# A change to a kernel

A Trainium2 kernel in Tile for eight cores. Each change is traced through the code before it is run; then its result is given, and at the end why.

## The inputs

From the reference program:

~~~python
kernel_name = 'mk_prb_d2_jaxref_r8_932597'
~~~

The reference program's inputs, by name, type and shape, before any split over the cores:

~~~text
L0_attn_x: bfloat16 [2, 1024, 512]
L0_attn_Wq: bfloat16 [512, 512]
L0_attn_bq: bfloat16 [512]
L0_attn_Wk: bfloat16 [512, 16]
L0_attn_bk: bfloat16 [16]
L0_attn_Wv: bfloat16 [512, 16]
L0_attn_bv: bfloat16 [16]
L0_attn_Wo: bfloat16 [512, 512]
L0_attn_bo: bfloat16 [512]
L0_ffn_w_gate_up: bfloat16 [2752, 512]
L0_ffn_w_down: bfloat16 [512, 1376]
L1_attn_Wq: bfloat16 [512, 512]
L1_attn_Wk: bfloat16 [512, 128]
L1_attn_Wv: bfloat16 [512, 128]
L1_attn_Wo: bfloat16 [512, 512]
L1_ffn_W_base: bfloat16 [512, 512]
L1_ffn_b_base: bfloat16 [512]
L1_ffn_W_router: bfloat16 [8, 512]
L1_ffn_lora_A: bfloat16 [8, 16, 512]
L1_ffn_lora_B: bfloat16 [8, 512, 16]
~~~

## The kernel

This version passes the check below. Parts that the changes do not touch are left out, as marked.

~~~python
import numpy as np
from concourse import bass, mybir
BF = mybir.dt.bfloat16
F32 = mybir.dt.float32
U32 = mybir.dt.uint32
ACT = mybir.ActivationFunctionType
OP = mybir.AluOpType
EPS = 1e-5
WGU = 4 * 344
WMI = 4 * 81
WDN = 12 * 64
WLB = 64
WTOT = WGU + WMI + WDN + WLB
OM = WGU
OD = WGU + WMI
OL = WGU + WMI + WDN
KV0 = 256 + 34
KV1 = 128 + 136
def input_shard_spec():
    s = ("core_a", "core_b", "hbm")
    return {
        "L0_ffn_w_gate_up": (s, None),
        "L0_ffn_w_down": (s, None),
        "L1_ffn_W_base": (s, None),
        "L1_ffn_W_router": (s, None),
        "L1_ffn_lora_A": (s, None, None),
        "L1_ffn_lora_B": (None, s, None),
    }
def _rope_tables():
    inv = 1.0 / 10000.0 ** (np.arange(0, 16, 2, dtype=np.float32) / np.float32(16))
    ang = np.arange(1024, dtype=np.float32)[:, None] * inv[None, :].astype(np.float32)
    cos, sin = np.cos(ang).astype(np.float32), np.sin(ang).astype(np.float32)
    r = np.arange(128)
    pair = (r % 16) // 2
    c = cos[:, pair].T
    s = sin[:, pair].T * np.where(r % 2 == 0, 1.0, -1.0)[:, None]
    both = np.stack([c, s]).astype(np.float32)
    return np.ascontiguousarray(both.reshape(2, 128, 8, 128).transpose(2, 1, 0, 3))
def _perm():
    p = np.zeros((128, 128), np.float32)
    r = np.arange(128)
    p[r, r ^ 1] = 1.0
    return p
def _fallback_tables():
    q = 128.0 * np.arange(8, dtype=np.float32)[:, None, None] + np.arange(128, dtype=np.float32)[None, :, None]
    rel = q - 128.0 * np.arange(8, dtype=np.float32)[None, None, :]
    return np.ascontiguousarray(rel), np.tile(np.arange(128, dtype=np.float32), (128, 1))
def _core_table():
    t = np.zeros((8, 128, 8), np.float32)
    r = np.arange(128)
    for pid in range(8):
        j = pid % 4
        for k in range(1, 4):
            t[pid, :, k - 1] = 1.0 if (j + k) % 4 > j else 0.0
            t[pid, :, k + 2] = 1.0 - t[pid, 0, k - 1]
        t[pid, :, 6] = (r // 16) % 2 == 0
        t[pid, :, 7] = (r // 16) % 2 == 1
    return t
def kernel(tc, ins, outs):
# ... lines 60 to 64 left out
    with ExitStack() as es:
        pool = es.enter_context(tc.sbuf_pool(name="main", bufs=1))
        work = es.enter_context(tc.sbuf_pool(name="work", bufs=2))
# ... lines 68 to 72 left out
        def T(name, shape, dt=BF):
            return pool.tile(list(shape), dt, name=name)
# ... lines 75 to 94 left out
        sems = cc.sems
        def bcast(k, dst, src):
            cc.remote_dma_broadcast_einops(dst, src, remote_sem=sems[k], repeat="R p f -> S p R f")
            cc.wait_inc(sems[k], 16, acquire=[dst])
        ps = nc.sync.partition_id()
        offB = nc.sync.snap((ps + (ps & 4)) * 128)
# ... lines 101 to 109 left out
        wps = psS3.tile([128, 1536], F32, name="s3")
# ... lines 111 to 113 left out
        for c in range(2):
            nc.sync.dma_start(out=xs[c][:], in_=x[bass.ds(offs[c], 128), :])
        def ld(name, shape, src, eng=None, dt=BF):
            t = T(name, shape, dt)
            (eng or nc.sync).dma_start(out=t[:], in_=src)
            return t
        def row(name, src, n, eng=None):
            return ld(name, [128, n], src[:].unsqueeze(0).to_broadcast([128, n]), eng)
        wk = ld("wk", [128, 4, 16], ins["L0_attn_Wk"][:].rearrange("(k p) n -> p k n", p=128), nc.scalar)
# ... lines 123 to 146 left out
        wo1 = T("wo1", [128, 4, 512])
# ... lines 148 to 172 left out
        ident = T("ident", [128, 128])
# ... lines 174 to 199 left out
        kv1s = [T("kv1sB", [128, KV1]), T("kv1sA", [128, KV1])]
        for c in range(2):
            nc.gpsimd.memset(kv1s[c][:, 128:264], 1.0)
        def misc(shape, dt=F32):
            return psM.tile(shape, dt, name="misc")
        def ln_stats(src):
            st = work.tile([128, 6], F32, name="bnst")
            nc.vector.bn_stats(st[:], src)
            mv = work.tile([128, 2], F32, name="bnmv")
            nc.vector.bn_aggr(mv[:], st[:])
            ve = work.tile([128, 1], F32, name="bnve")
            nc.vector.tensor_scalar(out=ve[:], in0=mv[:, 1:2], scalar1=EPS, scalar2=None, op0=OP.add)
            rs = work.tile([128, 1], F32, name="bnrs")
            nc.gpsimd.tensor_tensor(out=rs[:], in0=ve[:], in1=mhalf[:], op=OP.pow)
            return mv, rs
        def ln_apply(src, mr):
            xn = work.tile([128, 512], BF, name="xn")
            nc.vector.tensor_scalar(
                out=xn[:], in0=src, scalar1=mr[0][:, 0:1], scalar2=mr[1][:, 0:1], op0=OP.subtract, op1=OP.mult
            )
            return xn
        def ln_T(xn, tp):
            for k in range(4):
                nc.tensor.transpose(tp[:, k, :], xn[:, 128 * k : 128 * k + 128], ident[:])
        xnT = T("xnT", [128, 4, 2, 128])
        Q0 = [T("Q0B", [128, 2, 4, 128]), T("Q0A", [128, 2, 4, 128])]
        kvp = psA.tile([128, 512], F32, name="acc")
        def k0():
            xa = [xnT[:, k].rearrange("p c n -> p (c n)") for k in range(4)]
            for k in range(4):
                nc.tensor.matmul(kvp[:, 0:256], lhsT=wkr[:, k], rhs=xa[k], start=(k == 0), stop=False)
            nc.tensor.matmul(kvp[:, 0:256], lhsT=bkr[:], rhs=inv[:], start=False, stop=True)
# ... lines 232 to 245 left out
        def q0_mm(c, qp, ct, o=0):
            for k in range(4):
                nc.tensor.matmul(qp[:, ct - o, :], lhsT=wq[:, k, 128 * ct : 128 * ct + 128], rhs=xnT[:, k, c], start=(k == 0), stop=False)
            nc.tensor.matmul(qp[:, ct - o, :], lhsT=bq[:, 128 * ct : 128 * ct + 128], rhs=inv[:, 0:128], start=False, stop=True)
        def q0_ev(c, qp):
            for a in range(2):
                nc.vector.tensor_scalar(
                    out=Q0[c][:, a], in0=qp[:], scalar1=ctab[:, 6 + a : 7 + a], scalar2=None, op0=OP.mult
                )
# ... lines 255 to 260 left out
        gps = [psS3.tile([128, 688], BF, name="s3"), psS2.tile([128, 688], BF, name="s2")]
        def wt_gu(kk):
            tp = gps[kk][:].rearrange("p (a b) -> p a b", a=2)
            for kl in range(2):
                k = 2 * kk + kl
                for t, sz in ((0, 128), (1, 128), (2, 88)):
                    nc.tensor.transpose(
                        tp[:, kl, 128 * t : 128 * t + sz], st_gu[0:sz, t, 128 * k : 128 * k + 128], ident[0:sz, 0:sz]
                    )
            nc.scalar.activation(wsend[:, 688 * kk : 688 * kk + 688], gps[kk][:], ACT.Copy)
        def wt_m():
            tp = misc([128, 4, 82], BF)
            for k in range(4):
                nc.tensor.transpose(tp[:, k, 0:81], st_m[:, 128 * k : 128 * k + 128], ident[0:81, 0:81])
            nc.vector.tensor_copy(wsendm[:, 0:WMI].rearrange("p (k c) -> p k c", k=4), tp[:, :, 0:81])
# ... lines 276 to 291 left out
        def wt_lb():
            tp = misc([128, 64], BF)
            nc.tensor.transpose(tp[:], st_lb[:].rearrange("p e r -> p (e r)"), ident[0:64, 0:64])
            nc.vector.tensor_copy(wsendm[:, WMI : WMI + WLB], tp[:])
            bcast(9, every_m[:], wsendm[:])
# ... lines 297 to 321 left out
        def gu_w(R, t, sz, k):
            if k == 0:
                return every_g0[:, R, 128 * t : 128 * t + sz]
            return every_g1[:, R, 344 * (k - 1) + 128 * t : 344 * (k - 1) + 128 * t + sz]
        def mi_w(k, c0, c1):
            return every_m[:, :, 81 * k + c0 : 81 * k + c1]
        hT = T("hT", [128, 12, 2, 128])
        def ffn_tile(idx):
# ... lines 330 to 332 left out
            def mm(u):
                fp = misc([128, 256])
                for k in range(4):
                    nc.tensor.matmul(
                        fp[0:sz], lhsT=gu_w(R + 4 * u, t, sz, k), rhs=xnT[:, k].rearrange("p c n -> p (c n)"),
                        start=(k == 0), stop=(k == 3),
                    )
                return fp
            def p0():
                g = mm(0)
                th = work.tile([128, 256], F32, name="th")
                nc.scalar.activation(th[0:sz], g[0:sz], ACT.Tanh, scale=0.5)
                box["g"], box["th"] = g, th
            def p1():
                g, th = box["g"], box["th"]
                t1 = work.tile([128, 256], F32, name="t1")
                nc.vector.scalar_tensor_tensor(out=t1[0:sz], in0=th[0:sz], scalar=1.0, in1=g[0:sz], op0=OP.add, op1=OP.mult)
                u = mm(1)
                nc.vector.tensor_tensor(out=hT[0:sz, idx].rearrange("p c n -> p (c n)"), in0=t1[0:sz], in1=u[0:sz], op=OP.mult)
            return [p0, p1]
        okt = T("okt", [128, 12, 16], F32)
        nc.gpsimd.memset(okt[:], 1.0)
        nphase = [0]
        class Stream:
            def __init__(self):
                self.q = []
                self.cols = 0
                self.slot = 0
                self.lag = []
                self.fill = []
                self.ncap = 0
                self.warm = {}
                self.warm2 = {}
                self.late_ends = False
                self.pre = None
            def cap(self):
                return 1536 if self.ncap % 2 == 0 else 1024
            def tile(self):
                if self.pre is None:
                    if self.cap() == 1536:
                        self.pre = psS3.tile([128, 1536], F32, name="s3")
                    else:
                        self.pre = psS2.tile([128, 1024], F32, name="s2")
                return self.pre
            def prewarm(self, k):
                t = self.tile()
                for _ in range(k):
                    nc.tensor.matmul(t[:, 0:512], lhsT=inv[:, 0:128], rhs=warm[:], start=True, stop=True)
            def add(self, u):
                self.q.append(u)
                self.cols += u["cols"]
                if self.cols >= self.cap():
                    self.emit()
            def emit(self):
                if not self.q:
                    return
                us, n, cap = self.q, self.cols, self.cap()
                self.q, self.cols = [], 0
                s = self.tile()
                self.pre = None
                self.ncap += 1
                for _ in range(self.warm.get(self.slot, 0)):
                    nc.tensor.matmul(s[:, 0:512], lhsT=inv[:, 0:128], rhs=warm[:], start=True, stop=True)
                o = 0
                for u in us:
                    i = u["i"]
                    nc.tensor.matmul(
                        s[:, o : o + u["cols"]], lhsT=u["k"]()[32 * i : 32 * i + 32, :], rhs=u["q"]()[32 * i : 32 * i + 32],
                        start=(o % 512 == 0), stop=True, tile_position=(32 * i, 0), skip_group_check=True,
                    )
                    u["o"] = o
                    o += u["cols"]
                o = 0
                while o < len(us):
                    if us[o].get("mask"):
                        e = o
                        while e < len(us) and us[e].get("mask") and us[e]["o"] // 512 == us[o]["o"] // 512:
                            e += 1
                        a0, a1 = us[o]["o"], us[e - 1]["o"] + us[e - 1]["cols"]
                        nc.tensor.matmul(
                            s[:, a0:a1], lhsT=ident[:], rhs=tri[:, 0 : a1 - a0], start=False, stop=True, skip_group_check=True
                        )
                        o = e
                    else:
                        o += 1
                p = ppool.tile([128, 1536], BF, name="p")
                nc.scalar.activation(p[:, 0:n], s[:, 0:n], ACT.Exp, scale=0.25)
                self.lag.append((us, p))
                if len(self.lag) > 2:
                    self.flush()
                self.run_fill()
                if self.warm2.get(self.slot, 0):
                    d = misc([128, 512])
                for _ in range(self.warm2.get(self.slot, 0)):
                    nc.tensor.matmul(d[:], lhsT=inv[:, 0:128], rhs=warm[:], start=True, stop=True)
                self.slot += 1
            def later(self, k, f):
                self.fill.append((self.slot + k, f))
            def run_fill(self):
                self.fill.sort(key=lambda e: e[0])
                while self.fill and self.fill[0][0] <= self.slot:
                    self.fill.pop(0)[1]()
# ... lines 435 to 452 left out
            def finish(self, u):
                for acc, dst, v in u["av"]:
                    for (lft, fn) in list(acc["ends"]):
                        if acc["left"] <= lft:
                            acc["ends"].remove((lft, fn))
                            fn(acc.get())
            def drain(self):
                self.emit()
                while self.lag:
                    self.flush()
                    self.slot += 1
                    self.run_fill()
                while self.fill:
                    self.fill.pop(0)[1]()
        class Acc(dict):
            def __init__(self, left):
                super().__init__(left=left, first=True, ends=[], t=None)
            def get(self):
                if self["t"] is None:
                    self["t"] = psA.tile([128, 16, 17], F32, name="acc")
                return self["t"]
        def dst_h(t, h):
            return t[:, h, :]
        def dst_a(t, h):
            return t[:, 2 * h + 1, :]
        def dst_2(t, h):
            return t[:].rearrange("p h d -> p (h d)")[:, 34 * h : 34 * h + 34]
        st = Stream()
        def normalize(acc, dst, ni, ncol):
            nh = ni * ncol
            r = work.tile([128, 16], F32, name="rden")
            nc.vector.reciprocal(r[:, 0:nh], acc[:, :, 16])
            nc.vector.tensor_tensor(
                out=dst, in0=acc[:, :, 0:16].rearrange("p (i c) d -> p i c d", c=ncol),
                in1=r[:, 0:nh].rearrange("p (i c) -> p i c", c=ncol).unsqueeze(3).to_broadcast([128, ni, ncol, 16]), op=OP.mult,
            )
            nc.vector.tensor_tensor(out=okt[:, nphase[0], 0:nh], in0=acc[:, :, 16], in1=r[:, 0:nh], op=OP.max)
            nphase[0] += 1
        def acc_out(t):
            u = work.tile([128, 16, 17], F32, name="accS")
            nc.vector.tensor_copy(u[:], t[:])
            return u
        kvl0 = T("kvl0", [128, 3, KV0])
        def recv_kv0(t):
            nc.vector.tensor_copy(kvl0[:, t - 1, :], every_kv0[:, bass.ds(partner[t], 1), :].rearrange("p o f -> p (o f)"))
        o0 = [T("o0B", [128, 512]), T("o0A", [128, 512])]
        def phase0(c, a, on_end):
            acc = Acc(32)
            def end(t):
                if (c, a) != (1, 1):
                    t = acc_out(t)
                normalize(t, o0[c][:, 256 * a : 256 * a + 256].rearrange("p (c i d) -> p i c d", c=4, i=4), 4, 4)
                on_end(c, a)
# ... lines 506 to 519 left out
        Q1 = T("Q1", [128, 2, 2, 4, 128])
# ... lines 521 to 523 left out
        def prep_w1():
            nc.gpsimd.tensor_tensor(out=x1[0][:], in0=xs[0][:], in1=bo[:], op=OP.add)
            nc.gpsimd.tensor_copy(perm[:], permf[:])
            vq = wq1r[:].rearrange("p k (g c d) -> p k c g d", g=8, c=4)
            for k in range(4):
                for ct in range(4):
                    nc.gpsimd.tensor_copy(wq1[:, k, ct].rearrange("p (g d) -> p g d", g=8), vq[:, k, ct])
        def z_begin(c):
            zt[c] = misc([128, 512])
            if c == 1:
                nc.tensor.matmul(zt[c][:], lhsT=ident[:], rhs=xs[c][:], start=True, stop=False)
                nc.tensor.matmul(zt[c][:], lhsT=inv[:, 0:128], rhs=bo[:], start=False, stop=False)
        def z_down(c, k0_, k1_):
            for k in range(k0_, k1_):
                sz = 88 if k % 3 == 2 else 128
                nc.tensor.matmul(
                    zt[c][:], lhsT=hT[0:sz, k, c], rhs=every_d[0:sz, :, 64 * k : 64 * k + 64],
                    start=(c == 0 and k == 0), stop=False,
                )
        oTs = {}
        def z_T(c, a):
            tp = misc([128, 2, 128], BF)
            for k in range(2):
                nc.tensor.transpose(tp[:, k, :], o0[c][:, 256 * a + 128 * k : 256 * a + 128 * k + 128], ident[:])
            if (c, a) not in oTs:
                oTs[c, a] = T(f"oT{c}{a}", [128, 2, 128])
            nc.vector.tensor_copy(oTs[c, a][:], tp[:])
        def z_wo(c, a):
            for k in range(2):
                nc.tensor.matmul(zt[c][:], lhsT=oTs[c, a][:, k], rhs=wo0[:, 2 * a + k], start=False, stop=(a == 1 and k == 1))
        xn1 = {}
        mrs = {}
        def post0_ln0(c):
            if c == 0:
                nc.vector.tensor_tensor(out=x1[c][:], in0=zt[c][:], in1=x1[c][:], op=OP.add)
            mrs[c] = ln_stats(x1[c][:] if c == 0 else zt[c][:])
            if c == 1:
                nc.scalar.activation(x1[c][:], zt[c][:], ACT.Copy)
        def post0_ln1(c):
            xn1[c] = ln_apply(x1[c][:], mrs[c])
        def post0_T(c):
            tp = misc([128, 4, 128], BF)
            ln_T(xn1[c], tp)
            nc.vector.tensor_copy(xn1T[:, :, c, :], tp[:])
        def rope_begin(pa, c, n, name):
            ab = []
            for t in range(2):
                u = work.tile([128, n, 128], BF, name=f"rp{t}{name}")
                nc.vector.tensor_tensor(out=u[:], in0=pa, in1=rope[c][:, t : t + 1, :].to_broadcast([128, n, 128]), op=OP.mult)
                ab.append(u)
            return ab
        def rope_end(ab, rt):
            nc.tensor.matmul(rt, lhsT=ident[:], rhs=ab[0][:], start=True, stop=False, skip_group_check=True)
            nc.tensor.matmul(rt, lhsT=perm[:], rhs=ab[1][:], start=False, stop=True, skip_group_check=True)
            return rt
        bx = {}
        def post0_k(c):
            kp = misc([128, 2, 128])
            for k in range(4):
                nc.tensor.matmul(kp[:, 0, :], lhsT=wk1[:, k], rhs=xn1T[:, k, c], start=(k == 0), stop=(k == 3))
            bx["k", c] = rope_begin(kp[:, 0:1, :], c, 1, "k"), kp[:, 0:1, :]
            bx["v", c] = kp
        def post0_v(c):
            kp = bx["v", c]
            for k in range(4):
                nc.tensor.matmul(kp[:, 1, :], lhsT=xn1T[:, k, c], rhs=wv1[:, k], start=(k == 0), stop=(k == 3), skip_group_check=True)
            nc.vector.tensor_copy(
                kv1s[c][:, 128:264].rearrange("p (g d) -> p g d", d=17)[:, :, 0:16], kp[:, 1].rearrange("p (g d) -> p g d", d=16)
            )
        def post0_kv0(c):
            post0_k(c)
            post0_v(c)
        def post0_kv1(c, send=True):
            rt = rope_end(*bx["k", c])
            if c == 1:
                nc.scalar.activation(kv1s[c][:, 0:128].unsqueeze(1), rt, ACT.Copy)
            else:
                nc.vector.tensor_copy(kv1s[c][:, 0:128].unsqueeze(1), rt)
            if send:
                bcast(2 + c, every_kv1[:, c], kv1s[c][:])
        def post0_q0(c, h):
            qp = misc([128, 2, 128])
            for cl in range(2):
                for k in range(4):
                    nc.tensor.matmul(qp[:, cl, :], lhsT=wq1[:, k, 2 * h + cl], rhs=xn1T[:, k, c], start=(k == 0), stop=(k == 3))
            bx["q", c, h] = rope_begin(qp[:], c, 2, f"q{h}"), qp[:]
        def post0_q1(c, h, act=False, aa=(0, 1)):
            rt = bx["q", c, h][1]
            if aa[0] == 0:
                rope_end(*bx["q", c, h])
            for a in aa:
                dst = Q1[:, c, a, 2 * h : 2 * h + 2]
                if act:
                    nc.scalar.activation(dst, rt, ACT.Copy, scale=ctab[:, 6 + a : 7 + a])
                else:
                    nc.vector.tensor_scalar(out=dst, in0=rt, scalar1=ctab[:, 6 + a : 7 + a], scalar2=None, op0=OP.mult)
        def post0_x1(c):
            nc.gpsimd.tensor_tensor(out=x1[c][:], in0=x1[c][:], in1=bb[:], op=OP.add)
        loraA = T("loraA", [128, 4, 8, 16])
        def prep_lora():
            for k in range(4):
                nc.gpsimd.tensor_copy(loraA[:, k], mi_w(k, 64, 80))
        def ffn1(c):
            bxf = {}
            def s0():
                lp = misc([128, 8])
                for k in range(4):
                    nc.tensor.matmul(lp[:], lhsT=xn1T[:, k, c], rhs=mi_w(k, 80, 81).rearrange("p r o -> p (r o)"), start=(k == 0), stop=(k == 3))
                lg = work.tile([128, 8], F32, name="lg")
                nc.vector.tensor_copy(lg[:], lp[:])
                m8 = work.tile([128, 8], F32, name="m8")
                i8 = work.tile([128, 8], U32, name="i8")
                nc.vector.max_with_indices(m8[:], i8[:], lg[:])
                fi = work.tile([128, 2], F32, name="fi")
                nc.vector.tensor_copy(fi[:], i8[:, 0:2])
                dl = work.tile([128, 1], F32, name="dl")
                nc.vector.tensor_tensor(out=dl[:], in0=m8[:, 1:2], in1=m8[:, 0:1], op=OP.subtract)
                bxf["fi"], bxf["dl"] = fi, dl
            def s1():
                fi = bxf["fi"]
                ee = work.tile([128, 1], F32, name="ee")
                nc.scalar.activation(ee[:], bxf["dl"][:], ACT.Exp)
                den = work.tile([128, 1], F32, name="den")
                nc.vector.tensor_scalar(out=den[:], in0=ee[:], scalar1=1.0, scalar2=0.5, op0=OP.add, op1=OP.mult)
                w0 = work.tile([128, 1], F32, name="w0")
                nc.vector.reciprocal(w0[:], den[:])
                w1 = work.tile([128, 1], F32, name="w1")
                nc.vector.tensor_tensor(out=w1[:], in0=w0[:], in1=ee[:], op=OP.mult)
                s0_ = work.tile([128, 8], F32, name="s0")
                nc.vector.tensor_scalar(out=s0_[:], in0=iota8[:], scalar1=fi[:, 0:1], scalar2=w0[:, 0:1], op0=OP.is_equal, op1=OP.mult)
                s1_ = work.tile([128, 8], F32, name="s1")
                nc.vector.tensor_scalar(out=s1_[:], in0=iota8[:], scalar1=fi[:, 1:2], scalar2=w1[:, 0:1], op0=OP.is_equal, op1=OP.mult)
                we = work.tile([128, 8], BF, name="we")
                nc.vector.tensor_tensor(out=we[:], in0=s0_[:], in1=s1_[:], op=OP.add)
                wr = work.tile([128, 8, 16], BF, name="wr")
                nc.vector.tensor_copy(wr[:], we[:].unsqueeze(2).to_broadcast([128, 8, 16]))
                bxf["wr"] = wr
            def s2():
                hp = misc([128, 2, 128])
                nc.tensor.matmul(hp[:, 0, :], lhsT=bxf["wr"][:].rearrange("p e r -> p (e r)"), rhs=ident[:], start=True, stop=True)
                for k in range(4):
                    nc.tensor.matmul(hp[:, 1, :], lhsT=loraA[:, k].rearrange("p e r -> p (e r)"), rhs=xn1T[:, k, c], start=(k == 0), stop=(k == 3))
                wT = work.tile([128, 128], F32, name="wT")
                nc.vector.tensor_copy(wT[:], hp[:, 0, :])
                hs = work.tile([128, 128], BF, name="hs")
                nc.vector.tensor_tensor(out=hs[:], in0=hp[:, 1, :], in1=wT[:], op=OP.mult)
                bxf["hs"] = hs
            def s3(k0_, k1_):
                if k0_ == 0:
                    bxf["z"] = misc([128, 512])
                z = bxf["z"]
                for k in range(k0_, k1_):
                    nc.tensor.matmul(z[:], lhsT=xn1T[:, k, c], rhs=mi_w(k, 0, 64), start=(k == 0), stop=False)
                if k1_ == 4:
                    nc.tensor.matmul(z[:], lhsT=bxf["hs"][:], rhs=every_m[:, :, WMI : WMI + WLB], start=False, stop=True)
                    nc.vector.tensor_tensor(out=x1[c][:], in0=z[:], in1=x1[c][:], op=OP.add)
            return [s0, s1, s2, lambda: s3(0, 2), lambda: s3(2, 4)]
        KVP = T("KVP", [128, 3, KV1])
        KS = T("KS", [128, 3, 128])
        VS = T("VS", [128, 3, 8, 2, 17])
        QS = T("QS", [128, 3, 2, 4, 128])
        ev1 = every_kv1[:].rearrange("p c r f -> p (c r) f")
        def recv_cross(t):
            src = every_kv1[:, 0][:, bass.ds(partner[t], 1), :].rearrange("p o f -> p (o f)")
            nc.vector.tensor_copy(KVP[:, t - 1], src)
        def recv_sel(t):
            src = ev1[:, bass.ds(isel[t], 1), :].rearrange("p o f -> p (o f)")
            nc.vector.tensor_copy(KS[:, t - 1], src[:, 0:128])
            for a in range(2):
                m = ctab[:, t - 1 : t] if a else ctab[:, t + 2 : t + 3]
                nc.vector.tensor_scalar(out=VS[:, t - 1, :, a], in0=src[:, 128:264].rearrange("p (g d) -> p g d", d=17), scalar1=m, scalar2=None, op0=OP.mult)
        def recv_q(t, a, h):
            nc.vector.tensor_copy(
                QS[:, t - 1, a, 2 * h : 2 * h + 2].rearrange("p c n -> p (c n)"),
                Q1[:, bass.ds(qsel[t], 1), a, 2 * h : 2 * h + 2].rearrange("p o c n -> p (o c n)"),
            )
        def vg(t):
            return lambda i, a: t[:, 17 * (2 * i + a) : 17 * (2 * i + a) + 17]
        O1 = T("O1", [128, 2, 4, 128])
        o1 = [O1[:, 0], O1[:, 1]]
        pB = T("pB", [128, 2, 16, 17], F32)
        dq = []
        def diagB(a):
            acc = Acc(4)
            if a == 0:
                acc["ends"].append((0, lambda t: nc.scalar.activation(pB[:, a], t[:], ACT.Copy)))
            else:
                acc["ends"].append((0, lambda t: nc.vector.tensor_copy(pB[:, a], t[:])))
            for i in range(4):
                dq.append({
                    "i": i, "a": a, "cols": 512, "h": 4 * i, "mask": True,
                    "k": lambda: kv1s[0][:, 0:128], "q": lambda: Q1[:, 0, a].rearrange("p c n -> p (c n)"),
                    "av": [(acc, dst_h, vg(kv1s[0][:, 128:264]))],
                })
        def job(kind, t=0):
            if kind == "diagA":
                return kv1s[1][:, 0:128], Q1[:, 1], dst_a, vg(kv1s[1][:, 128:264]), True
            if kind == "own":
                return kv1s[0][:, 0:128], Q1[:, 1], dst_a, vg(kv1s[0][:, 128:264]), False
            if kind == "cross":
                return KVP[:, t - 1, 0:128], Q1[:, 1], dst_a, vg(KVP[:, t - 1, 128:264]), False
            return KS[:, t - 1], QS[:, t - 1], dst_2, lambda i, a: VS[:, t - 1, 2 * i + a].rearrange("p s d -> p (s d)"), False
        okf = T("okf", [128, 12, 16])
        ok9 = T("ok9", [128, 9], F32)
        okr = T("okr", [128, 1], F32)
        def flag_early():
            nc.vector.tensor_scalar(out=okf[:], in0=okt[:], scalar1=1.0e20, scalar2=None, op0=OP.is_le)
            nc.vector.tensor_reduce(out=ok9[:, 8:9], in_=okf[:], op=OP.min, axis=mybir.AxisListType.XY)
        def flip(ap, d):
            dims = [list(v) for v in ap.ap]
            off = ap.offset + dims[d][0] * (dims[d][1] - 1)
            dims[d][0] = -dims[d][0]
            return bass.AP(tensor=ap.tensor, offset=off, ap=dims)
        def flag_late(dst):
            nc.vector.tensor_scalar(out=ok9[:, 0:8], in0=okt[:, 11, 0:8], scalar1=1.0e20, scalar2=None, op0=OP.is_le)
            nc.vector.tensor_reduce(out=okr[:], in_=ok9[:], op=OP.min, axis=mybir.AxisListType.X)
            nc.vector.tensor_copy(dst, okr[:].to_broadcast([128, 2]))
        def phase1(ph, order, on_end):
            a, ch = ph // 2, ph % 2
            jobs = [job(*o) for o in order]
            total = 4 * len(jobs)
            acc = Acc(total)
            seq = [j[2] is dst_2 for pr in range(0, len(jobs), 2) for _ in range(4) for j in jobs[pr : pr + 2]]
            lastB = max(n for n, v in enumerate(seq) if v) + 1
            pBv = pB[:, a].rearrange("p (i c) d -> p i c d", c=4)[:, :, 2 * ch : 2 * ch + 2, :]
            def sec(t, s_):
                return t[:].rearrange("p (h s) d -> p h s d", s=2)[:, :, s_]
            def addB(out, t):
                nc.vector.tensor_tensor(
                    out=out.rearrange("p (i c) d -> p i c d", c=2), in0=sec(t, 0).rearrange("p (i c) d -> p i c d", c=2), in1=pBv, op=OP.add
                )
            def fin(t):
                t = acc_out(t)
                addB(sec(t, 0), t)
                r = work.tile([128, 16], F32, name="rden")
                nc.vector.reciprocal(r[:], t[:, :, 16])
                for s_ in range(2):
                    nc.vector.tensor_tensor(
                        out=O1[:, s_, ph].rearrange("p (h d) -> p h d", d=16), in0=sec(t, s_)[:, :, 0:16],
                        in1=r[:].rearrange("p (h s) -> p h s", s=2)[:, :, s_].unsqueeze(2).to_broadcast([128, 8, 16]), op=OP.mult,
                    )
                nc.vector.tensor_tensor(out=okt[:, nphase[0]], in0=t[:, :, 16], in1=r[:], op=OP.max)
                nphase[0] += 1
                on_end(2, ph)
            def finB(t):
                u = work.tile([128, 8, 17], F32, name="accB")
                addB(u[:], t)
                normalize(u[:], o1[0][:, ph].rearrange("p (i c d) -> p i c d", i=4, c=2), 4, 2)
                flag_early()
                on_end(0, ph)
            def finA(t):
                nphase[0] = 11
                normalize(sec(t, 1), o1[1][:, ph].rearrange("p (i c d) -> p i c d", i=4, c=2), 4, 2)
                on_end(1, ph)
            acc["ends"] += [(0, fin)] if ph < 3 else [(total - lastB, finB), (0, finA)]
            for pr in range(0, len(jobs), 2):
                for i in range(4):
                    for ks, q, dst, v, diag in jobs[pr : pr + 2]:
                        st.add({
                            "i": i, "a": a, "cols": 256, "h": 2 * i, "mask": diag,
                            "k": lambda ks=ks: ks, "q": lambda q=q: q[:, a, 2 * ch : 2 * ch + 2].rearrange("p c n -> p (c n)"),
                            "av": [(acc, dst, v)],
                        })
            st.emit()
        O1T = T("O1T", [128, 2, 4, 128])
        o1T = [O1T[:, 0], O1T[:, 1]]
        ov = out[:].rearrange("b (k p) n -> b k p n", p=128)
        def o1_T(c, ph):
            tp = misc([128, 128], BF)
            nc.tensor.transpose(tp[:], o1[c][:, ph], ident[:])
            nc.vector.tensor_copy(o1T[c][:, ph], tp[:])
        def o1_T2(ph):
            tp = misc([128, 2, 128], BF)
            for c in range(2):
                nc.tensor.transpose(tp[:, c], o1[c][:, ph], ident[:])
            nc.vector.tensor_copy(O1T[:, :, ph], tp[:])
        zl = [None, None]
        def z1_pre(c):
            zl[c] = misc([128, 512])
            for ph in range(3):
                nc.tensor.matmul(
                    zl[c][:], lhsT=o1T[c][:, ph], rhs=wo1[:, ph], start=(ph == 0), stop=False, skip_group_check=True,
                )
        def post1(c):
            z = zl[c]
            if c == 0:
                nc.tensor.matmul(z[:], lhsT=o1T[c][:, 3], rhs=wo1[:, 3], start=False, stop=True, skip_group_check=True)
                y = work.tile([128, 512], BF, name="yB")
                nc.vector.tensor_tensor(out=y[:], in0=z[:], in1=x1[c][:], op=OP.add)
                bcast(4, every_yB[:], y[:])
                for b in range(2):
                    nc.sync.dma_start(out=ov[b, 0:4].rearrange("k p n -> p k n"), in_=every_yB[:, 4 * b : 4 * b + 4])
                return
            for h in range(2):
                n0, n1 = 256 * h, 256 * h + 256
                nc.tensor.matmul(z[:, n0:n1], lhsT=o1T[c][:, 3], rhs=wo1[:, 3, n0:n1], start=False, stop=(h == 1), skip_group_check=True)
            ys = [work.tile([128, 258], BF, name="yA") for _ in range(2)]
            flag_late(ys[1][:, 256:258])
            for h in range(2):
                n0, n1 = 256 * h, 256 * h + 256
                nc.vector.tensor_tensor(out=ys[h][:, 0:256], in0=z[:, n0:n1], in1=x1[c][:, n0:n1], op=OP.add)
                bcast(5 + h, every_yA[h][:], ys[h][:, 0 : 256 + 2 * h])
            for h in range(2):
                n0, n1 = 256 * h, 256 * h + 256
                for b in range(2):
                    dst = ov[b, 4:8][:, :, n0:n1].rearrange("k p n -> p k n")
                    eng = nc.sync if b == 0 else nc.scalar
                    eng.dma_start(out=flip(dst, 1), in_=every_yA[h][:, 4 * b : 4 * b + 4, 0:256])
        badi = T("badi", [1, 1], mybir.dt.int32)
        def any_bad():
            nc.vector.tensor_reduce(out=okr[:], in_=every_yA[1][:, :, 256], op=OP.min, axis=mybir.AxisListType.X)
            cnt = misc([1, 1])
            nc.tensor.matmul(cnt[:], lhsT=okr[:], rhs=mhalf[:], start=True, stop=True)
            nc.vector.tensor_scalar(out=badi[:], in0=cnt[:], scalar1=-63.75, scalar2=None, op0=OP.is_ge)
            return nc.values_load(badi[0:1, 0:1], min_val=0, max_val=1)
        def safe_head(i, q, kk, vv, mask, dst, first, last, flip):
            s = psS3.tile([128, 1536], F32, name="s3") if flip else psS2.tile([128, 1024], F32, name="s2")
            for h in range(2):
                sl = slice(512 * h, 512 * h + 512)
                nc.tensor.matmul(s[:, sl], lhsT=q[32 * i : 32 * i + 32], rhs=kk(h, i), start=True, stop=True, tile_position=(32 * i, 0))
                if mask is not None:
                    nc.tensor.matmul(s[:, sl], lhsT=ident[:], rhs=mask[:, sl], start=False, stop=True, skip_group_check=True)
            mx = work.tile([128, 1], F32, name="bnve")
            nc.vector.tensor_reduce(out=mx[:], in_=s[:, 0:1024], op=OP.max, axis=mybir.AxisListType.X)
            nm = work.tile([128, 1], F32, name="bnrs")
            nc.vector.tensor_scalar(out=nm[:], in0=mx[:], scalar1=-0.25, scalar2=None, op0=OP.mult)
            p = ppool.tile([128, 1536], BF, name="p")
            nc.scalar.activation(p[:, 0:1024], s[:, 0:1024], ACT.Exp, scale=0.25, bias=nm[:])
            tp = misc([128, 8, 128], BF)
            for m in range(8):
                nc.tensor.transpose(tp[:, m], p[:, 128 * m : 128 * m + 128], ident[:])
            pt = ppool.tile([128, 1536], BF, name="p")
            nc.vector.tensor_copy(pt[:, 0:1024].rearrange("p (m n) -> p m n", n=128), tp[:])
            for m in range(8):
                nc.tensor.matmul(
                    dst, lhsT=pt[:, 128 * m : 128 * m + 128], rhs=vv(m), start=(first and m == 0), stop=(last and m == 7),
                    skip_group_check=True,
                )
        def safe_norm(t, dst, c0, c1):
            v = t[:].rearrange("p (i c) d -> p i c d", c=4)[:, :, c0:c1]
            n = c1 - c0
            r = work.tile([128, 16], F32, name="rden")
            rv = r[:, 0 : 4 * n].rearrange("p (i c) -> p i c", c=n)
            nc.vector.reciprocal(rv, v[:, :, :, 16])
            nc.vector.tensor_tensor(
                out=dst, in0=v[:, :, :, 0:16], in1=rv.unsqueeze(3).to_broadcast([128, 4, n, 16]), op=OP.mult
            )
        def rerun():
            sx = nc.dram_tensor("safe_x1", (16, 128, 512), F32)
            sn = nc.dram_tensor("safe_xn", (16, 128, 512), BF)
            sq = nc.dram_tensor("safe_q", (16, 128, 1024), BF)
            sk = nc.dram_tensor("safe_kv", (16, 128, KV1), BF)
            def row2(ap):
                return ap.rearrange("o p f -> p (o f)")
            kb0 = wsend[:, 0 : 4 * KV0].rearrange("p (t f) -> p t f", f=KV0)
            kb1 = hT[:].rearrange("p a b c -> p (a b c)")[:, 0 : 8 * KV1].rearrange("p (t f) -> p t f", f=KV1)
            mask = wsend[:, 0:1024]
            def tiles_of(r):
                return [r + (r & 4), (r & 4) * 2 + 7 - (r & 3)]
            with tc.For_i(0, 8, 1) as r:
# ... lines 884 to 894 left out
                for c in range(2):
# ... lines 896 to 899 left out
                    for a in range(2):
                        t = psA.tile([128, 16, 17], F32, name="acc")
# ... lines 902 to 935 left out
            with tc.For_i(0, 8, 1) as r:
# ... lines 937 to 943 left out
                for c in range(2):
                    rel = work.tile([128, 8], F32, name="lg")
# ... lines 946 to 951 left out
                    for a in range(2):
                        t = psA.tile([128, 16, 17], F32, name="acc")
# ... lines 954 to 969 left out
                    y = work.tile([128, 512], BF, name="yB")
                    nc.vector.tensor_tensor(out=y[:], in0=z[:], in1=x1[c][:], op=OP.add)
                    nc.sync.dma_start(out=ob[bass.ds(tl[c] * 128, 128), :], in_=y[:])
        def at(n, f):
            st.fill.append((n, f))
        def seq(n, fs, step=1):
            for m, f in enumerate(fs):
                at(n + m * step, f)
# ... lines 978 to 981 left out
        def q0A(h):
            if h == 0:
                qbox["q"] = misc([128, 4, 128])
            q0_mm(1, qbox["q"], 2 * h)
            q0_mm(1, qbox["q"], 2 * h + 1)
            if h == 1:
                q0_ev(1, qbox["q"])
# ... lines 989 to 992 left out
        for idx in range(12):
            seq(F0 + 2 * idx, ffn_tile(idx))
        at(14, prep_w1)
        at(26, prep_lora)
# ... lines 997 to 1008 left out
        at(Z0 + 11, lambda: post0_kv0(0))
        at(Z0 + 12, lambda: post0_q0(0, 0))
        at(Z0 + 13, lambda: post0_kv1(0))
        at(Z0 + 14, lambda: post0_q1(0, 0))
        at(Z0 + 14, lambda: post0_q0(0, 1))
        at(Z0 + 16, lambda: post0_q1(0, 1))
        at(Z0 + 15, lambda: z_begin(1))
        for r in range(6):
# ... lines 1017 to 1021 left out
        def on_end0(c, a):
            pass
# ... lines 1024 to 1035 left out
        for u in dq[0:3]:
            st.add(u)
        z_T(1, 1)
        st.prewarm(2)
        z_wo(1, 1)
        post0_ln0(1)
        for u in dq[3:5]:
            st.add(u)
        for u in dq[5:8]:
            st.add(u)
        post0_ln1(1)
        post0_T(1)
        st.prewarm(2)
        post0_q0(1, 0)
        post0_k(1)
        us, p = st.lag.pop(0)
        st.lag = [(us[:1], p), (us[1:], p)] + st.lag
        post0_q1(1, 0, True, (0,))
        st.flush()
        post0_v(1)
        post0_kv1(1)
        post0_x1(1)
        def on_end1(c, ph):
            if ph < 3:
                st.later(2, lambda: o1_T2(ph))
            elif c == 0:
                st.later(1, lambda: o1_T(0, 3))
                st.later(1, lambda: z1_pre(0))
                st.later(1, lambda: post1(0))
                st.later(2, lambda: z1_pre(1))
            else:
                while st.fill:
                    st.fill.pop(0)[1]()
                o1_T(1, 3)
                post1(1)
        base = st.slot
        for t in range(1, 4):
            at(base + 1, lambda t=t: recv_q(t, 0, 0))
            at(base + 6, lambda t=t: recv_q(t, 0, 1))
            at(base + 8, lambda t=t: recv_q(t, 1, 0))
            at(base + 9, lambda t=t: recv_q(t, 1, 1))
        at(base, lambda: post0_q1(1, 0, False, (1,)))
        at(base + 1, lambda: post0_q0(1, 1))
        at(base + 3, lambda: post0_q1(1, 1))
        for t in range(1, 4):
            at(base + 2, lambda t=t: recv_sel(t))
        for n0, c in ((base + 4, 0), (base + 12, 1)):
            for dn, f in zip((0, 1, 4, 5, 6), ffn1(c)):
                at(n0 + dn, f)
        A1 = [("own",)] + [("cross", t) for t in (1, 2, 3)]
        V1 = [("var", t) for t in (1, 2, 3)]
        for n in range(base, base + 25):
            st.warm2[n] = 1 + (n - base + st.ncap + 1) % 2
        for n in (base + 9, base + 10, base + 17, base + 18):
            st.warm2[n] = 0
        for n in range(base, base + 5):
            st.warm2[n] = 2
        st.warm2[base + 1] = 1
        st.warm[base + 25] = st.warm[base + 26] = 1
        for ph in range(3):
            phase1(ph, A1 + [("diagA",)] + V1, on_end1)
        st.late_ends = True
        phase1(3, V1 + A1 + [("diagA",)], on_end1)
        st.drain()
        with tc.If(any_bad() != 0):
            rerun()
~~~

## The check

Each version is built for the chip and then run in the instruction-level simulator with its race detector on. The run must end, and the outputs must be finite and agree with the reference within bounds. A version can fail by a data race, a semaphore race, a deadlock, NaN or inf, wrong values, a read of memory that it has not written, or a refusal by the build. The simulator fills memory that was never written with NaN and refuses most reads of bytes that still belong to an earlier tile. Tile gives a tile its slot at its first write; tiles of one tag take their slots in the order in which the code first writes them, while other ready work may be reordered; a deadlock over slots is found when the kernel is built.

## Change 1, to the kernel above

~~~diff
--- before.py
+++ after.py
@@ -717,74 +717,100 @@
                 })
         def job(kind, t=0):
             if kind == "diagA":
-                return kv1s[1][:, 0:128], Q1[:, 1], dst_a, vg(kv1s[1][:, 128:264]), True
+                return kv1s[1][:, 0:128], Q1[:, 1], dst_h, vg(kv1s[1][:, 128:264]), True
             if kind == "own":
-                return kv1s[0][:, 0:128], Q1[:, 1], dst_a, vg(kv1s[0][:, 128:264]), False
+                return kv1s[0][:, 0:128], Q1[:, 1], dst_h, vg(kv1s[0][:, 128:264]), False
             if kind == "cross":
-                return KVP[:, t - 1, 0:128], Q1[:, 1], dst_a, vg(KVP[:, t - 1, 128:264]), False
+                return KVP[:, t - 1, 0:128], Q1[:, 1], dst_h, vg(KVP[:, t - 1, 128:264]), False
             return KS[:, t - 1], QS[:, t - 1], dst_2, lambda i, a: VS[:, t - 1, 2 * i + a].rearrange("p s d -> p (s d)"), False
         okf = T("okf", [128, 12, 16])
-        ok9 = T("ok9", [128, 9], F32)
+        ok9 = T("ok9", [128, 17], F32)
+        pA = T("pA", [128, 2, 16, 17], F32)
         okr = T("okr", [128, 1], F32)
         def flag_early():
             nc.vector.tensor_scalar(out=okf[:], in0=okt[:], scalar1=1.0e20, scalar2=None, op0=OP.is_le)
-            nc.vector.tensor_reduce(out=ok9[:, 8:9], in_=okf[:], op=OP.min, axis=mybir.AxisListType.XY)
+            nc.vector.tensor_reduce(out=ok9[:, 16:17], in_=okf[:], op=OP.min, axis=mybir.AxisListType.XY)
         def flip(ap, d):
             dims = [list(v) for v in ap.ap]
             off = ap.offset + dims[d][0] * (dims[d][1] - 1)
             dims[d][0] = -dims[d][0]
             return bass.AP(tensor=ap.tensor, offset=off, ap=dims)
         def flag_late(dst):
-            nc.vector.tensor_scalar(out=ok9[:, 0:8], in0=okt[:, 11, 0:8], scalar1=1.0e20, scalar2=None, op0=OP.is_le)
+            nc.vector.tensor_scalar(out=ok9[:, 0:16], in0=okt[:, 11, :], scalar1=1.0e20, scalar2=None, op0=OP.is_le)
             nc.vector.tensor_reduce(out=okr[:], in_=ok9[:], op=OP.min, axis=mybir.AxisListType.X)
             nc.vector.tensor_copy(dst, okr[:].to_broadcast([128, 2]))
-        def phase1(ph, order, on_end):
-            a, ch = ph // 2, ph % 2
-            jobs = [job(*o) for o in order]
-            total = 4 * len(jobs)
-            acc = Acc(total)
-            seq = [j[2] is dst_2 for pr in range(0, len(jobs), 2) for _ in range(4) for j in jobs[pr : pr + 2]]
-            lastB = max(n for n, v in enumerate(seq) if v) + 1
-            pBv = pB[:, a].rearrange("p (i c) d -> p i c d", c=4)[:, :, 2 * ch : 2 * ch + 2, :]
-            def sec(t, s_):
-                return t[:].rearrange("p (h s) d -> p h s d", s=2)[:, :, s_]
-            def addB(out, t):
-                nc.vector.tensor_tensor(
-                    out=out.rearrange("p (i c) d -> p i c d", c=2), in0=sec(t, 0).rearrange("p (i c) d -> p i c d", c=2), in1=pBv, op=OP.add
-                )
+        def unit(j, a, i, ch, acc):
+            ks, q, dst, v, diag = j
+            n = 4 if ch is None else 2
+            c0 = 0 if ch is None else 2 * ch
+            return {
+                "i": i, "a": a, "cols": 128 * n, "h": 4 * i + c0 if dst is dst_h else 2 * i, "mask": diag,
+                "k": lambda: ks, "q": lambda: q[:, a, c0 : c0 + n].rearrange("p c n -> p (c n)"), "av": [(acc, dst, v)],
+            }
+        def quarter(t, ch):
+            return t.rearrange("p (i c) d -> p i c d", c=4)[:, :, 2 * ch : 2 * ch + 2]
+        def put(ph, s_, src, r, c=2):
+            nc.vector.tensor_tensor(
+                out=O1[:, s_, ph].rearrange("p (i c d) -> p i c d", i=4, c=2), in0=src[:, :, :, 0:16],
+                in1=r.unsqueeze(3).to_broadcast([128, 4, 2, 16]), op=OP.mult,
+            )
+        def passA(a, on_end):
+            jobs = [job(*o) for o in (("cross", 1), ("cross", 2), ("cross", 3), ("diagA",))]
+            if a == 0:
+                acc = Acc(32)
+                acc["ends"].append((0, lambda t: nc.vector.tensor_copy(pA[:, 0], t[:])))
+                for ch in range(2):
+                    for pr in (0, 2):
+                        for i in range(4):
+                            for j in jobs[pr : pr + 2]:
+                                st.add(unit(j, 0, i, ch, acc))
+                return
+            acc = Acc(16)
+            def fin(t):
+                u = work.tile([128, 16, 17], F32, name="accS")
+                nc.vector.tensor_tensor(out=u[:], in0=t[:], in1=pA[:, 1], op=OP.add)
+                r = work.tile([128, 16], F32, name="rden")
+                nc.vector.reciprocal(r[:], u[:, :, 16])
+                rv = r[:].rearrange("p (i c) -> p i c", c=4)
+                for ch in range(2):
+                    put(2 + ch, 1, quarter(u[:], ch), rv[:, :, 2 * ch : 2 * ch + 2])
+                nc.vector.tensor_tensor(out=okt[:, 11], in0=u[:, :, 16], in1=r[:], op=OP.max)
+                on_end()
+            acc["ends"].append((0, fin))
+            for n in (3, 0, 1, 2):
+                for i in range(4):
+                    st.add(unit(jobs[n], 1, i, None, acc))
+            st.emit()
+        def passV(a, ch, on_end):
+            ph = 2 * a + ch
+            acc = Acc(16)
             def fin(t):
                 t = acc_out(t)
-                addB(sec(t, 0), t)
+                sec = [t[:].rearrange("p (i c s) d -> p i c s d", c=2, s=2)[:, :, :, s_] for s_ in range(2)]
+                nc.vector.tensor_tensor(out=sec[0], in0=sec[0], in1=quarter(pB[:, a], ch), op=OP.add)
+                if a == 0:
+                    nc.vector.tensor_tensor(out=sec[1], in0=sec[1], in1=quarter(pA[:, 0], ch), op=OP.add)
+                else:
+                    nc.gpsimd.tensor_copy(quarter(pA[:, 1], ch), sec[1])
                 r = work.tile([128, 16], F32, name="rden")
                 nc.vector.reciprocal(r[:], t[:, :, 16])
-                for s_ in range(2):
-                    nc.vector.tensor_tensor(
-                        out=O1[:, s_, ph].rearrange("p (h d) -> p h d", d=16), in0=sec(t, s_)[:, :, 0:16],
-                        in1=r[:].rearrange("p (h s) -> p h s", s=2)[:, :, s_].unsqueeze(2).to_broadcast([128, 8, 16]), op=OP.mult,
-                    )
-                nc.vector.tensor_tensor(out=okt[:, nphase[0]], in0=t[:, :, 16], in1=r[:], op=OP.max)
+                rv = r[:].rearrange("p (i c s) -> p i c s", c=2, s=2)
+                for s_ in range(2 - a):
+                    put(ph, s_, sec[s_], rv[:, :, :, s_])
+                if a == 0:
+                    nc.vector.tensor_tensor(out=okt[:, nphase[0]], in0=t[:, :, 16], in1=r[:], op=OP.max)
+                else:
+                    tv, rr = (v.rearrange("p (h s) -> p h s", s=2)[:, :, 0] for v in (t[:, :, 16], r[:]))
+                    nc.vector.tensor_tensor(out=okt[:, nphase[0], 0:8], in0=tv, in1=rr, op=OP.max)
                 nphase[0] += 1
-                on_end(2, ph)
-            def finB(t):
-                u = work.tile([128, 8, 17], F32, name="accB")
-                addB(u[:], t)
-                normalize(u[:], o1[0][:, ph].rearrange("p (i c d) -> p i c d", i=4, c=2), 4, 2)
-                flag_early()
-                on_end(0, ph)
-            def finA(t):
-                nphase[0] = 11
-                normalize(sec(t, 1), o1[1][:, ph].rearrange("p (i c d) -> p i c d", i=4, c=2), 4, 2)
-                on_end(1, ph)
-            acc["ends"] += [(0, fin)] if ph < 3 else [(total - lastB, finB), (0, finA)]
-            for pr in range(0, len(jobs), 2):
+                on_end(a, ch)
+            acc["ends"].append((0, fin))
+            own = job("own")
+            jobs = [job("var", t) for t in (1, 2, 3)] + [own[:2] + (dst_a,) + own[3:]]
+            for pr in (0, 2):
                 for i in range(4):
-                    for ks, q, dst, v, diag in jobs[pr : pr + 2]:
-                        st.add({
-                            "i": i, "a": a, "cols": 256, "h": 2 * i, "mask": diag,
-                            "k": lambda ks=ks: ks, "q": lambda q=q: q[:, a, 2 * ch : 2 * ch + 2].rearrange("p c n -> p (c n)"),
-                            "av": [(acc, dst, v)],
-                        })
-            st.emit()
+                    for j in jobs[pr : pr + 2]:
+                        st.add(unit(j, a, i, ch, acc))
         O1T = T("O1T", [128, 2, 4, 128])
         o1T = [O1T[:, 0], O1T[:, 1]]
         ov = out[:].rearrange("b (k p) n -> b k p n", p=128)
@@ -798,9 +824,9 @@
                 nc.tensor.transpose(tp[:, c], o1[c][:, ph], ident[:])
             nc.vector.tensor_copy(O1T[:, :, ph], tp[:])
         zl = [None, None]
-        def z1_pre(c):
+        def z1_pre(c, n=3):
             zl[c] = misc([128, 512])
-            for ph in range(3):
+            for ph in range(n):
                 nc.tensor.matmul(
                     zl[c][:], lhsT=o1T[c][:, ph], rhs=wo1[:, ph], start=(ph == 0), stop=False, skip_group_check=True,
                 )
@@ -816,7 +842,10 @@
                 return
             for h in range(2):
                 n0, n1 = 256 * h, 256 * h + 256
-                nc.tensor.matmul(z[:, n0:n1], lhsT=o1T[c][:, 3], rhs=wo1[:, 3, n0:n1], start=False, stop=(h == 1), skip_group_check=True)
+                for ph in (2, 3):
+                    nc.tensor.matmul(
+                        z[:, n0:n1], lhsT=o1T[c][:, ph], rhs=wo1[:, ph, n0:n1], start=False, stop=(h == 1 and ph == 3), skip_group_check=True
+                    )
             ys = [work.tile([128, 258], BF, name="yA") for _ in range(2)]
             flag_late(ys[1][:, 256:258])
             for h in range(2):
@@ -1055,23 +1084,30 @@
         post0_v(1)
         post0_kv1(1)
         post0_x1(1)
-        def on_end1(c, ph):
-            if ph < 3:
+        def on_endV(a, ch):
+            ph = 2 * a + ch
+            if a == 0:
                 st.later(2, lambda: o1_T2(ph))
-            elif c == 0:
-                st.later(1, lambda: o1_T(0, 3))
-                st.later(1, lambda: z1_pre(0))
-                st.later(1, lambda: post1(0))
-                st.later(2, lambda: z1_pre(1))
-            else:
-                while st.fill:
-                    st.fill.pop(0)[1]()
-                o1_T(1, 3)
-                post1(1)
+                return
+            if ch == 1:
+                flag_early()
+            st.later(2, lambda: o1_T(0, ph))
+            if ch == 1:
+                st.later(2, lambda: z1_pre(0))
+                st.later(2, lambda: post1(0))
+                st.later(4, lambda: z1_pre(1, 2))
+        def on_endA():
+            while st.fill:
+                st.fill.pop(0)[1]()
+            tp = misc([128, 2, 128], BF)
+            for k in range(2):
+                nc.tensor.transpose(tp[:, k], o1[1][:, 2 + k], ident[:])
+            nc.vector.tensor_copy(O1T[:, 1, 2:4], tp[:])
+            post1(1)
         base = st.slot
         for t in range(1, 4):
-            at(base + 1, lambda t=t: recv_q(t, 0, 0))
-            at(base + 6, lambda t=t: recv_q(t, 0, 1))
+            at(base + 3, lambda t=t: recv_q(t, 0, 0))
+            at(base + 5, lambda t=t: recv_q(t, 0, 1))
             at(base + 8, lambda t=t: recv_q(t, 1, 0))
             at(base + 9, lambda t=t: recv_q(t, 1, 1))
         at(base, lambda: post0_q1(1, 0, False, (1,)))
@@ -1082,8 +1118,6 @@
         for n0, c in ((base + 4, 0), (base + 12, 1)):
             for dn, f in zip((0, 1, 4, 5, 6), ffn1(c)):
                 at(n0 + dn, f)
-        A1 = [("own",)] + [("cross", t) for t in (1, 2, 3)]
-        V1 = [("var", t) for t in (1, 2, 3)]
         for n in range(base, base + 25):
             st.warm2[n] = 1 + (n - base + st.ncap + 1) % 2
         for n in (base + 9, base + 10, base + 17, base + 18):
@@ -1092,10 +1126,11 @@
             st.warm2[n] = 2
         st.warm2[base + 1] = 1
         st.warm[base + 25] = st.warm[base + 26] = 1
-        for ph in range(3):
-            phase1(ph, A1 + [("diagA",)] + V1, on_end1)
-        st.late_ends = True
-        phase1(3, V1 + A1 + [("diagA",)], on_end1)
+        passA(0, None)
+        for a in range(2):
+            for ch in range(2):
+                passV(a, ch, on_endV)
+        passA(1, on_endA)
         st.drain()
         with tc.If(any_bad() != 0):
             rerun()
~~~

### Trace

1. The diff in order.
 - `job`: diagA, own and cross change from `dst_a` to `dst_h`.
 - `ok9` grows 9 to 17 columns; the new `pA` [128,2,16,17] F32 adds 2176 bytes per partition; `flag_early` and `flag_late` use new columns.
 - `phase1` is replaced by `unit`, `quarter`, `put`, `passA` (acc of 32 or 16 units) and `passV` (acc of 16). The work tag `accB` goes.
 - `z1_pre` gains `n`; `post1(1)` adds the matmuls of ph 2 to those of ph 3.
 - `on_end1` becomes `on_endV` and `on_endA`.
 - `recv_q(t,0,0)` moves from base+1 to base+3, and `recv_q(t,0,1)` from base+6 to base+5.
 - `A1`, `V1` and `late_ends` go. The order becomes `passA(0)`, four `passV`, `passA(1)`.

2. Space: plus 2176 and 32 bytes, minus two `accB` slots of 544 bytes. Growth is about 1.1 KiB, and the total cannot be formed because pools are left out.

3. Is the arithmetic of the split complete? A tile: cross, diagA, own and section 1 of var. For a=0, `pA[:, 0]` holds cross and diagA, and `passV` adds it to section 1 (own plus var). For a=1, `passV` stores section 1 into `pA[:, 1]`, and `fin` in `passA` adds it. B tile: section 0 plus `pB`. With `dst_h`, h = 4i+c0, and `quarter` takes heads 4i+2ch+c; section 1 sits at 2(2i+c)+1, so the two agree. The sums close.

4. Are the operands legal? `nc.gpsimd.tensor_copy(quarter(pA[:, 1], ch), sec[1])` reads `t = acc_out(t)`, which is SBUF, so the Trainium skill's PSUM page ban on GpSimd access to PSUM is not met. In `fin` of `passA` the add has one PSUM input (`t`) and one SBUF input (`pA`), within the limit of one.

5. Accumulator counts: `passA(0)` has 2 x 2 x 4 x 2 = 32 units; `passA(1)` 4 x 4 = 16; `passV` 2 x 4 x 2 = 16. Each matches its `Acc`. `flush` is partly left out, so the placing of `first` and the order of ends inside a batch stay unseen.

6. Banks of the score tiles. Inner loops give two units of one i, 256 columns each, so a bank carries one row tile while batches are even. Caps alternate 1536 and 1024, that is 6 and 4 units. The dq adds of 3, 2 and 3 units at 512 columns fit 1536, 1024, 1536, so the next cap is 1024. The 96 small units make 9 pairs of batches (90), then 4, then 2 left in a 1536 tile. `passA(1)` adds 512 twice, giving offsets 0, 256, 512, 1024: no unit crosses a bank. The next caps take 2,3,2,3,2 units, and 2 are left for `st.emit()`. With diagA first, masked units are 512 wide in separate banks, the width dq already uses with `tri`. This closes.

7. Flags. Four `normalize` calls in phase 0 are implied by the four (c,a) ends (body partly left out), so `passV` takes rows 4 to 7 and `passA` row 11. `flag_early` reads row 11 as 1.0 from the memset. `flag_late` writes `ok9[:, 0:16]` and `flag_early` writes column 16, so all 17 columns are written before the reduce.

8. Output projection. `z1_pre(1, 2)` starts the group with ph 0 and 1, and `post1(1)` adds ph 2 and 3 on each half with `start=False`. `on_endA` empties `st.fill` first, then transposes ph 2 and 3 into `O1T[:, 1, 2:4]`. For c=0, `o1_T(0, 3)` is queued before `z1_pre(0)` and `post1(0)`; the sort is stable. Closes.

9. Who writes Q1 before the new reads? `unit` reads `q[:, a, c0 : c0 + n]` with q = `Q1[:, 1]`. For `passA(0)` at ch=1 this is `Q1[:, 1, 0, 2:4]`. Its writer is `post0_q1(1, 1)`, whose `dst = Q1[:, c, a, 2 * h : 2 * h + 2]` at h=1. It is queued by `at(base + 3, lambda: post0_q1(1, 1))`, a line the diff does not touch. The earlier `post0_q1(1, 0, True, (0,))` writes only chunks 0:2.

10. When is the first ch=1 unit emitted? Units 0 to 15 have ch=0, and 16 to 31 have ch=1. With cap 1024 first, slot base takes units 0-3, base+1 takes 4-9, base+2 takes 10-13, base+3 takes 14-19. Units 16-19 are therefore in slot base+3. With 1536 first the batches are 0-5, 6-9, 10-15, 16-19, and slot base+3 is wholly ch=1. Either parity puts ch=1 reads in slot base+3.

11. Does the fill of base+3 run before that batch? In `emit` the order is: the matmuls with `rhs=u["q"]()`, masks, Exp, `self.lag.append`, possibly `flush`, then `self.run_fill()`, then `self.slot += 1`. The fill of slot base+2 stops at entries `<= self.slot`, so an entry at base+3 waits for the call after the matmuls of base+3. Hence the scores of units 16-19 are traced before `post0_q1(1, 1)`. Tile orders by code order: the later copy becomes a write after that read, not its producer.

12. Was this order safe before? The old phase 0 was 32 units, all of ch=0, and ch=1 began with unit 32, after slot base+6. The reordering inside `passA(0)` brings ch=1 forward to unit 16; delaying `recv_q` does not help the direct reads of Q1.

13. Could other code have filled these bytes? `Q1` is a named tile in `main` with `bufs=1`; the printed writers are `post0_q1` calls only, and c=0 calls fill `Q1[:, 0]`. Lines 521-523 after its creation are left out, and no printed line shows a memset there. `recv_q` writes `QS`, not Q1.

14. Consequence. The bytes are of a fresh tile in a pool open from the start, so the simulator holds NaN there. The matmul gives NaN scores, Exp keeps NaN, and the acc for heads of ch=1 takes NaN into `pA[:, 0]`. The flag path (`is_le` on `okt`) could call `rerun`, but the NaN has already appeared on the way.

15. Smaller doubt: cross 2 now enters at the first batch, earlier than before. Where `recv_cross` is queued is left out, so nothing rests on it.

16. Ranking: the Q1 read in slot base+3 is certain on every schedule and is met first; the doubt of step 15 is only possible. Since unwritten bytes read as NaN rather than being refused, the forecast is NaN appearing in the scores, with a report of an unwritten read as the near alternative.

Verdict before the run: it produces NaN or inf (chance of passing: 5 in 100).

### Result

The version read memory that it had not written, or went out of bounds.

~~~text
concourse.bass_interp.WorkerFailure: Worker process crashed during simulation: 1 (exit code 1), 2 (exit code 1), 3 (exit code 1), 4 (exit code 1), 5 (exit code 1), 6 (exit code 1), 8 (exit code 1)
Worker 1 raised RuntimeError: Attempt to read data for sbuf tensor Q1_337 (id: 74) accessed memory that's uninitialized
(The other workers' errors are in this exception's `raised`, and on stderr.)
~~~

## Trying a fix

Steps 9 to 11 found this fault: worker 1's uninitialized Q1_337 is `Q1`, whose chunks 2:4 at c=1, a=0 are read in slot base+3 before that slot's fill runs `post0_q1(1, 1)`. The writer must run by base+2; its input `post0_q0(1, 1)` is already at base+1.

~~~diff
--- before.py
+++ after.py
@@ -1113,5 +1113,5 @@
         at(base, lambda: post0_q1(1, 0, False, (1,)))
         at(base + 1, lambda: post0_q0(1, 1))
-        at(base + 3, lambda: post0_q1(1, 1))
+        at(base + 2, lambda: post0_q1(1, 1))
         for t in range(1, 4):
             at(base + 2, lambda t=t: recv_sel(t))
~~~

The fill of base+2 is traced before the matmuls of base+3, so units 16 to 19 read written chunks on either capacity parity. `post0_q0(1, 1)` still comes one slot earlier, and its misc tile is held for less time, so no space is added. `recv_q(t, 0, 1)` at base+5 and the units of `passV` also come later than their writers. What remains is hidden by left-out lines: where `recv_cross` runs, and how `flush` treats batches with two accumulators. Chance of passing: 82 in 100.

The patched version passed the check.

The run confirms that one slot earlier is early enough; the patched version was not run on a chip. The patch cures the fault: the second half of the query is written before its first reader. It gives up only one of the two slots between `post0_q0(1, 1)` and the copy, and keeps the whole regrouping. Giving `passA(0)` its `ch` 1 units later would be another place. The forecast's doubts about `recv_cross` and `flush` lie in left-out lines; the check met no fault there.

## Why change 1 failed

Tile makes a write the producer only of reads that come after it in the code, and `emit` issues a batch's matmuls before it calls `self.run_fill()`, so a fill serves later slots only. Before the change, the `st.emit()` that ended each phase and the 32 units with `ch` 0 kept the first score matmul on the `ch` 1 chunks of `Q1[:, 1]` in slot base+7, and the `recv_q(t, 0, 1)` copies ran in the fill of base+6, both after the fill of base+3. A chip would also be harmed (not run), since the code makes the matmul use bytes that are not the query.

The trace in hindsight. The cause was reached; steps 9 to 11 decided it, and both cap parities in step 10 recount correctly. Two steps are false about how it shows. Step 14, "The matmul gives NaN scores", and step 16, "unwritten bytes read as NaN rather than being refused": the simulator refused the read itself, so no score was formed from those bytes. Step 16 did name that report as the near alternative.

The doubt of step 15, cross 2 arriving earlier, rested on left-out lines; the patched version keeps that order and passes, which settles it for the simulator. The same pass covers the part of `flush` that step 5 left unseen. Step 13 left lines after the creation of the query tile unseen; the refused read agrees with its reading that nothing there wrote the bytes.

To carry over. When units are reordered in a stream whose fills run after each batch's matmuls, recount the slot in which each operand slice is first read, and check that its fill is queued at an earlier slot.
